# A change to a kernel

A Trainium2 kernel in raw Bass. Each change is traced through the code before it is run; then its result is given, and at the end why.

## The inputs

The reference program's inputs, by name, type and shape:

~~~text
L0_attn_x: float32 [16, 512, 256]
L0_attn_Wq: float32 [256, 256]
L0_attn_bq: float32 [256]
L0_attn_Wk: float32 [256, 256]
L0_attn_bk: float32 [256]
L0_attn_Wv: float32 [256, 256]
L0_attn_bv: float32 [256]
L0_attn_gamma: float32 [256]
L0_attn_beta: float32 [256]
L0_ffn_router_w: float32 [8, 256]
L0_ffn_experts_bias: float32 [8]
L0_ffn_w1: float32 [8, 256, 512]
L0_ffn_w3: float32 [8, 256, 512]
L0_ffn_w2: float32 [8, 512, 256]
L0_ffn_sw1: float32 [1, 256, 512]
L0_ffn_sw3: float32 [1, 256, 512]
L0_ffn_sw2: float32 [1, 512, 256]
~~~

## The kernel

This version passes the check below. Parts that the changes do not touch are left out, as marked.

~~~python
from contextlib import ExitStack
import concourse.bass as bass
from concourse import mybir
ALU = mybir.AluOpType
ACT = mybir.ActivationFunctionType
AX_X = mybir.AxisListType.X
F32 = mybir.dt.float32
R32 = mybir.dt.float32r
BF16 = mybir.dt.bfloat16
U32 = mybir.dt.uint32
I32 = mybir.dt.int32
P = 128
HIGH_BITS = 0xFFFFF000
MASKED = -float(2**32)
INFINITE = 2.0**127
# ... lines 16 to 22 left out
def await_(engine, sem, count):
    if not isinstance(count, int) or count > 0:
        engine.wait_ge(sem, count)
def chain(engine, sem, per_batch):
    at = [0, 0]
    def begin(batch):
        at[:] = [batch, 0]
    def mark(ins):
        at[1] += 1
        ins.then_inc(sem, 1)
    def link(ins):
        mark(ins)
        engine.wait_ge(sem, at[0] * per_batch + at[1])
    def end():
        assert at[1] == per_batch, tuple(at)
    return begin, mark, link, end
def attention_phase(nc, t, part_dram, xn_dram, expert_rows, plan):
    B, S, C = t["x"].shape
    H = 16
    D = C // H
    NT = S // P
    NC = C // P
# ... lines 45 to 59 left out
    with ExitStack() as ctx:
        def sb(name, shape, dt=F32):
            return ctx.enter_context(nc.sbuf_tensor(name, shape, dt))
# ... lines 63 to 75 left out
        wqk = [sb(f"wqk_{s}", [P, NC, 2 * NC, P], R32) for s in "hl"]
        wv = [sb(f"wv_{s}", [P, NC, C + E], R32) for s in "hl"]
        x_sb, xn = sb("x_sb", [P, NT, C]), sb("xn", [P, NT, C])
        ln_a, ln_q, ln_t = sb("ln_a", [P, NT, C]), sb("ln_q", [P, NT, C]), sb("ln_t", [P, NT, C])
        lanes = sb("lanes", [P, NT, 16])
        brow, browp = ln_q[0:1, 0:2].rearrange("p t c -> p (t c)"), ln_q[0:1, 2:4].rearrange("p t c -> p (t c)")
# ... lines 82 to 87 stand in the diff
        xhl = sb("xhl", [P, 2, NC, S], R32)
        qf, r1 = sb("qf", [P, 2 * NC, S]), sb("r1", [P, 2 * NC, S])
        parts = sb("parts", [P, 3, 2 * NC, S], BF16)
        tri = r1[:, 0, 0:P]
        vtmp = sb("vtmp", [P, NT, C])
        q_aug = [sb(f"q_aug{i}", [P, H, S], BF16) for i in range(2)]
# ... lines 94 to 105 left out
        both, bothb = sb("both", [P, GT, E]), sb("bothb", [P, GT + 1, E], BF16)
# ... lines 107 to 109 left out
        trib, ones = sb("trib", [P, P], BF16), sb("ones", [P, P], BF16)
        chunk_at_i, chunk_at = sb("chunk_at_i", [P, CHUNKS], I32), sb("chunk_at", [P, CHUNKS])
        after = sb("after", [P, CHUNKS, E - 1])
        chunk_f = sb("chunk_f", [P, 2, CHUNKS])
        s_ps = [ps(f"s_ps{i}", [P, S]) for i in range(2)]
        st_ps = [ps(f"st_ps{i}", [P, S]) for i in range(2)]
# ... lines 116 to 130 stand in the diff
            [sem(f"{n}{i}") for i in range(2)] for n in (
                "qk_written", "aug_loaded", "nm_ready", "neg_ps", "neg_out", "neg_stored", "neg_loaded", "row_in",
                "scattered"))
        AUG_DMAS = 2 * NPAIR + 2
        s_units = []
        for half_ in range(2):
# ... lines 137 to 148 left out
        first_unit = {(g, j): min(u for u, v in enumerate(st_units) if v[:2] == (g, j))
                      for g in range(GROUPS) for j in range(NT)}
        last_unit = {(g, j): max(u for u, v in enumerate(st_units) if v[:2] == (g, j))
                     for g in range(GROUPS) for j in range(NT)}
        NPV = GROUPS * NT
        AT_NEG = (26, 2)
# ... lines 155 to 176 stand in the diff
        AT_RANK_LAST = 10
        AT_SLOT_LAST = (12, 13)
        AT_TABLE = (15, 17, 19)
        def group_at(i):
            return (i - 2) // GB if i >= 2 and (i - 2) % GB == 0 and i < B else None
        def scattered_in(i):
# ... lines 183 to 194 left out
        def _(sp):
# ... lines 196 to 201 left out
                sp.dma_start(x_sb[:], t["x"][b].rearrange("(t p) c -> p t c", p=P)).then_inc(x_in, 16)
            load_x(0)
            for dst, src in ((bv_b, t["bv"]), (rbias_b, t["rb"])):
                sp.dma_start(dst[:], src.rearrange("(a n) -> a n", a=1).to_broadcast([P, src.shape[0]])
                             ).then_inc(rows_in, 16)
            sp.dma_start(rw_sb[:], t["rw"]).then_inc(rows_in, 16)
# ... lines 208 to 214 stand in the diff
                await_(sp, xn_stored, 16 * (b + 1))
                sp.dma_start(xrow[:, b % 2], xn_dram[b].rearrange("(t p) c -> p t c", p=P)).then_inc(row_in[b % 2], 16)
            def fill_ends():
                await_(sp, table_ready, 1)
                for k in range(2):
                    await_(sp, scattered[k], 16 * 2 * NT * (B // 2))
# ... lines 221 to 225 left out
            def store_parts(b, tt):
# ... lines 227 to 229 left out
                for w in range(2):
                    await_(sp, b2_done, 2 * NC * b + 2 * tt + w + 1)
                    sp.dma_start(part_scr[w, :, tt].rearrange("a r n -> r a n"),
                                 parts[:, :, tt + NC * w, :]).then_inc(qk_written[tt], 16)
            def store_masks(b):
                await_(sp, mk_out, b + 1)
# ... lines 236 to 254 left out
            def body(i, par, tail, attend, maxima, project, norm):
                if maxima:
                    await_(sp, st_scored, NU * i)
# ... lines 258 to 261 left out
                if project:
                    store_norm(i + 2)
                if norm and (not isinstance(i, int) or i + 4 < B):
                    await_(sp, a_ready, i + 4)
                    load_x(i + 4)
                if project:
# ... lines 268 to 270 left out
                if tail:
                    await_(sp, o_normed, GROUPS * i)
                    sp.dma_start(part_dram[i - 1].rearrange("(t p) c -> p t c", p=P), y[:]).then_inc(y_stored, 16)
                if project:
                    if attend:
                        await_(sp, st_scored, NU * i + NU2)
# ... lines 277 to 288 left out
            await_(sp, xn_stored, 16 * B)
            await_(sp, y_stored, 16 * B)
        @block.gpsimd
        def _(pool):
# ... lines 293 to 298 left out
            gp.affine_select(out=identf[:], in_=identf[:], compare_op=ALU.is_equal, fill=0.0, base=0,
                             pattern=[[-1, P]], channel_multiplier=1).then_inc(consts, 1)
            gp.affine_select(out=cmaskf[:, 0], in_=cmaskf[:, 0], compare_op=ALU.is_ge, fill=MASKED, base=0,
                             pattern=[[-1, P]], channel_multiplier=1).then_inc(consts, 1)
            gp.affine_select(out=cmaskf[:, 1], in_=cmaskf[:, 1], compare_op=ALU.is_ge, fill=MASKED, base=0,
# ... lines 304 to 321 left out
            def second(b, k):
                u = TILE_ORDER[k]
                await_(pool, qf_ready, 2 * NC * b + k + 1)
                gp.tensor_tensor(r1[:, u], qf[:, u], parts[:, 0, u], ALU.subtract).then_inc(r1_done, 1)
            def third(b, k):
                u = TILE_ORDER[k]
                await_(pool, b1_done, 2 * NC * b + k + 1)
                gp.tensor_tensor(parts[:, 2, u], r1[:, u], parts[:, 1, u], ALU.subtract).then_inc(b2_done, 1)
            quot_begin, _, quot, quot_end = chain(pool, chain_quot, 5)
            def quotient(b):
                quot_begin(b)
                wide = [P, NT, C]
                high_root, low_root, minus_reciprocal = (
                    sm[:, k].rearrange("p (t o) -> p t o", o=1).to_broadcast(wide) for k in (DH, DL, NRD))
                product = r1[:, 0:2].rearrange("p a (t c) -> p (a t) c", c=C)
                await_(pool, q_ready, b + 1)
                await_(pool, b1_done, 2 * NC * b)
                quot(gp.tensor_tensor(ln_t[:], ln_q[:], high_root, ALU.mult))
                quot(gp.tensor_tensor(ln_t[:], ln_t[:], ln_a[:], ALU.subtract))
                quot(gp.tensor_tensor(product, ln_q[:], low_root, ALU.mult))
                quot(gp.tensor_tensor(ln_t[:], ln_t[:], product, ALU.add))
                quot(gp.tensor_tensor(product, ln_t[:], minus_reciprocal, ALU.mult))
                quot_end()
                await_(pool, xn_stored, 16 * b)
                await_(pool, xt_ps, NC * b)
                gp.tensor_tensor(xn[:], ln_q[:], product, ALU.add).then_inc(normed, 1)
            await_(pool, rows_in, 16 * 5)
            def body(i, par, tail, attend, maxima, project, norm):
                for b in scattered_in(i):
                    scatter(b)
                if project:
# ... lines 353 to 355 left out
                if project:
                    third(i + 2, 1)
                if norm:
                    await_(pool, v1_ready, i + 4)
                    gp.tensor_tensor(sm[:, 2], sm[:, 1], half[:], ALU.pow).then_inc(s1_ready, 1)
                if project:
                    second(i + 2, 2)
                if project:
# ... lines 364 to 370 left out
        def _(act):
            fn = nc.scalar.activation
            def exps(b, u):
                g, j, h, heads = st_units[u]
                w = S - P * j
                await_(act, st_scored, NU * b + u + 1)
                if u == first_unit[g, j]:
                    await_(act, pv_done, NPV * b + NT * g + j - 1)
                fn(pT[:, j % 2, h:h + heads, 0:w], unit_view(st_ps[u % 2], heads, w), ACT.Exp).then_inc(exp_done, 1)
            def copy_out(b, g):
                await_(act, pv_done, NPV * b + NT * (g + 1))
                await_(act, o_ps, GROUPS * b + g - 1)
                fn(oTs[:, g % 2], oT[g % 2][:], ACT.Copy).then_inc(ot_copied, 1)
            def copy_neg(b, tt):
                await_(act, neg_ps[tt], b + 1)
                await_(act, neg_stored[tt], 16 * b)
                fn(negT[:, tt], misc[1][0:2 * HH, 0:S // 2].bitcast(BF16), ACT.Copy).then_inc(neg_out[tt], 1)
            def x_high(b, c):
                await_(act, xt_ps, NC * b + c + 1)
                fn(xhl[:, 0, c], misc[1 - c][:], ACT.Copy).then_inc(xh_done, 1)
            def tile_out(b, k):
                u = TILE_ORDER[k]
                await_(act, qk_ps, 2 * NC * b + k + 1)
                if k == 0:
                    await_(act, b2_done, 2 * NC * b)
                await_(act, qk_written[k // 2], 32 * b)
# ... lines 397 to 402 stand in the diff
                    if attend:
                        exps(i, s)
                    if s == AT_COPY[3] and tail:
                        copy_out(i - 1, 3)
                    if s == AT_NEG_OUT[1] and attend:
                        copy_neg(i, 1)
                    if s == AT_RELU and maxima:
                        await_(act, v_out, NT * (i + 2))
                        await_(act, pv_done, NPV * i)
                        fn(v_aug[1 - par][:, :, :, 0:D], vtmp[:].rearrange("p t (h d) -> p t h d", h=H),
                           ACT.Relu).then_inc(vaug_done, 1)
                    if s in AT_X and project:
# ... lines 415 to 420 stand in the diff
                        await_(act, mk_ps, i + 3)
                        await_(act, mk_stored, 16 * (i + 2))
                        fn(mkT[:], misc[1][0:2 * NT, 0:P // 2].bitcast(BF16), ACT.Copy).then_inc(mk_out, 1)
                    if s == AT_COPY[1] and attend:
                        copy_out(i, 1)
                    if s == AT_NEG_OUT[0] and maxima:
                        copy_neg(i + 1, 0)
                    if s == AT_SQUARE and norm:
                        await_(act, a_ready, i + 4)
                        fn(ln_t[:], ln_a[:], ACT.Square).then_inc(sq_done, 1)
# ... lines 431 to 434 left out
        def _(dve):
            vec = nc.vector
            _, setup_mark, setup, _ = chain(dve, setup_sem, 0)
# ... lines 438 to 455 left out
            for a in range(2):
                for c in range(NC):
                    src = wst[:, a, c].rearrange("p (t h d) -> p t d h", t=NC, h=HT)
                    hi, lo = (w[:, c, NC * a:NC * (a + 1)].rearrange("p t (d h) -> p t d h", h=HT) for w in wqk)
                    for tt in range(NC):
                        setup(vec.tensor_copy(hi[:, tt], src[:, tt]))
                        setup_mark(vec.tensor_tensor(lo[:, tt], src[:, tt], hi[:, tt].bitcast(F32), ALU.subtract))
            setup(vec.tensor_copy(wv[0][:, :, 0:C], wst[:, 2]))
            setup(vec.tensor_tensor(wv[1][:, :, 0:C], wst[:, 2], wv[0][:, :, 0:C].bitcast(F32), ALU.subtract))
# ... lines 465 to 469 left out
            await_(dve, rw_ps, 1)
            rwp = misc[0][:, 0:NC * E].rearrange("p (c e) -> p c e", c=NC)
            setup(vec.tensor_copy(wv[0][:, :, C:C + E], rwp))
            vec.tensor_tensor(wv[1][:, :, C:C + E], rwp, wv[0][:, :, C:C + E].bitcast(F32), ALU.subtract
                              ).then_inc(rw_cut, 1)
# ... lines 475 to 481 stand in the diff
                t1 = tree1[:].rearrange("p t (a b) -> p t a b", b=4)
                do(vec.tensor_tensor(t1[:, :, 0], v[:, :, 0], v[:, :, 1], ALU.add))
                do(vec.tensor_tensor(t1[:, :, 1], v[:, :, 2], v[:, :, 3], ALU.add))
                fold4(t1[:, :, 0], t1[:, :, 1], final, do)
            def fold4(a, b, final, do):
                do(vec.tensor_tensor(tree2[:], a, b, ALU.add))
                t2 = tree2[:].rearrange("p t (a b) -> p t a b", b=2)
                do(vec.tensor_tensor(tree3[:], t2[:, :, :, 0], t2[:, :, :, 1], ALU.add))
                do(vec.tensor_tensor(final, tree3[:, :, 0], tree3[:, :, 1], ALU.add))
            def ln_mean(b):
                ln_begin(b)
                await_(dve, x_in, 16 * (b + 1))
                ln(vec.tensor_reduce(lanes[:], x_sb[:].rearrange("p t (k l) -> p t l k", l=16), AX_X, ALU.add))
            def ln_mean_fold(b):
# ... lines 496 to 501 stand in the diff
            def ln_var(b):
                await_(dve, sq_done, b + 1)
                ln(vec.tensor_reduce(lanes[:, :, 0:8], ln_t[:].rearrange("p t (w k) -> p t w k", k=C // 8), AX_X,
                                     ALU.add))
            def ln_var_fold(b):
                fold4(lanes[:, :, 0:4], lanes[:, :, 4:8], sm[:, SUM], ln)
                vec.tensor_scalar(sm[:, V1], sm[:, SUM], 1.0 / C, LN1_EPS, ALU.mult, ALU.add).then_inc(v1_ready, 1)
            s = [sm[:, k] for k in range(20)]
            def ln_root(b):
                await_(dve, s1_ready, b + 1)
                ln(vec.reciprocal(s[R0], s[S0]))
                ln(vec.tensor_tensor(s[Q1], s[V1], s[R0], ALU.mult))
                ln(vec.tensor_tensor(s[T1], s[Q1], s[S0], ALU.add))
                ln(vec.tensor_scalar(s[D1], s[T1], 0.5, None, ALU.mult))
                ln_mark(vec.reciprocal(s[R1], s[D1]))
                ln(vec.tensor_scalar(s[SH].bitcast(U32), s[D1].bitcast(U32), HIGH_BITS, None, ALU.bitwise_and))
            def ln_root_end(b):
                ln(vec.tensor_tensor(s[SL], s[D1], s[SH], ALU.subtract))
                ln(vec.tensor_tensor(s[REM], s[SH], s[SH], ALU.mult))
                ln(vec.tensor_tensor(s[T2], s[V1], s[REM], ALU.subtract))
                ln(vec.tensor_tensor(s[REM], s[SH], s[SL], ALU.mult))
                ln(vec.scalar_tensor_tensor(s[T3], s[REM], -2.0, s[T2], ALU.mult, ALU.add))
                ln(vec.tensor_tensor(s[T2], s[SL], s[SL], ALU.mult))
                ln(vec.tensor_tensor(s[REM], s[T3], s[T2], ALU.subtract))
                ln(vec.tensor_tensor(s[T3], s[REM], s[R1], ALU.mult))
                ln(vec.scalar_tensor_tensor(s[ROOT], s[T3], 0.5, s[D1], ALU.mult, ALU.add))
                ln_mark(vec.reciprocal(s[RD], s[ROOT]))
                ln(vec.tensor_scalar(s[DH].bitcast(U32), s[ROOT].bitcast(U32), HIGH_BITS, None, ALU.bitwise_and))
                ln_mark(vec.tensor_tensor(s[DL], s[ROOT], s[DH], ALU.subtract))
                ln(vec.tensor_scalar(s[NRD], s[RD], -1.0, None, ALU.mult))
            def ln_quotient(b):
                for i in range(NT):
                    last = vec.tensor_scalar(ln_q[:, i], ln_a[:, i], sm[:, RD, i:i + 1], None, ALU.mult)
                ln(last)
# ... lines 536 to 559 stand in the diff
                    await_(dve, vaug_done, b)
                bank = misc[V_BANK[q]]
                vec.tensor_tensor(vtmp[:, q], bank[:, 0:C], bv_b[:], ALU.add)
                vec.tensor_tensor(logits[:, b, q], bank[:, C:C + E], rbias_b[:], ALU.add).then_inc(v_out, 1)
            def row_maximum(b, u):
                q, h, heads, keys = s_units[u]
                await_(dve, s_scored, NU * b + u + 1)
                vec.tensor_reduce(mx[:, q, h:h + heads], unit_view(s_ps[u % 2], heads, keys), AX_X, ALU.max
                                  ).then_inc(s_max, 2)
            def minus_maxima(b, tt):
# ... lines 570 to 572 left out
                neg(vec.tensor_scalar(nm[:, tt, :, 0], m, -1.0, None, ALU.mult))
                vec.scalar_tensor_tensor(nm[:, tt, :, 1], m, -1.0, nm[:, tt, :, 0], ALU.mult, ALU.subtract
                                         ).then_inc(nm_ready[tt], 1)
            def normalise(b, g):
                await_(dve, o_ps, GROUPS * b + g + 1)
                await_(dve, o_normed, GROUPS * b + g)
                om = misc[O_BANK[g]][:].rearrange("p (t h e) -> p t h e", t=NT, h=GH)
                vec.tensor_tensor(rsum[:], om[:, :, :, D], mq[:, b].rearrange("p (t o) -> p t o", o=1).to_broadcast(
                    [P, NT, GH]), ALU.add).then_inc(chain_norm, 1)
                await_(dve, chain_norm, 2 * (GROUPS * b + g) + 1)
                vec.reciprocal(rsum[:], rsum[:]).then_inc(chain_norm, 1)
                await_(dve, chain_norm, 2 * (GROUPS * b + g) + 2)
                yg = y[:, :, GH * D * g:GH * D * (g + 1)].rearrange("p t (h d) -> p t h d", h=GH)
                vec.tensor_tensor(yg, om[:, :, :, 0:D], rsum[:].rearrange("p t (h o) -> p t h o", o=1).to_broadcast(
                    [P, NT, GH, D]), ALU.mult).then_inc(o_normed, 1)
            route_begin, _, route, route_end = chain(dve, chain_route, 16)
# ... lines 589 to 597 left out
            def best_value(g, a):
# ... lines 599 to 602 left out
                route(vec.tensor_reduce(best, group_scores(g, a), AX_X, ALU.max))
                route(vec.tensor_tensor(scan[:], group_scores(g, a), each(best), ALU.is_equal))
            def best_expert(g, a):
                route(vec.tensor_tensor(scan[:], scan[:], across(countdown[:]), ALU.mult))
                route(vec.tensor_reduce(first_of[:, a], scan[:], AX_X, ALU.max))
            def first_pick(g):
                route(vec.tensor_tensor(pick[:, 0], across(countdown[:]), each(first_of[:, 0]), ALU.is_equal))
                route(vec.scalar_tensor_tensor(both[:], pick[:, 0], LOWEST, group_scores(g, 0), ALU.mult, ALU.add))
            def second_pick(g):
                route(vec.tensor_tensor(pick[:, 1], across(countdown[:]), each(first_of[:, 1]), ALU.is_equal))
                vec.tensor_tensor(bothb[:, 0:GT], pick[:, 0], pick[:, 1], ALU.add).then_inc(both_ready, 1)
            def group_ranks(g):
                await_(dve, ranks_ready, g + 1)
                counts = misc[0][:, 0:(GT + 1) * E].rearrange("p (t e) -> p t e", e=E)
                route(vec.tensor_tensor(both[:], counts[:, 0:GT], across(carry[:]), ALU.add))
                vec.tensor_tensor(carry[:], counts[:, GT], carry[:], ALU.add).then_inc(ranks_read, 1)
                await_(dve, ranks_read, g + 1)
            def group_slots(g):
                for a in range(2):
                    route(vec.tensor_tensor(scan[:], pick[:, a], both[:], ALU.mult))
                    route(vec.tensor_reduce(plan["slot_f"][:, a, GT * g:GT * (g + 1)], scan[:], AX_X, ALU.add))
# ... lines 624 to 643 left out
            _, table_mark, table, _ = chain(dve, chain_table, 0)
            sizes, gaps = small[:, 2], plan["gaps"][:]
            def table_sizes():
                table_mark(vec.tensor_copy(carry_i[:], carry[:]))
                table(vec.tensor_scalar(small[:, 0], carry[:], float(S - 1), None, ALU.add))
# ... lines 649 to 652 left out
                table(vec.tensor_tensor(sizes, small[:, 0], region[:], ALU.subtract))
                table_mark(vec.tensor_scalar(gaps, sizes, -1.0, float(STRIDE), ALU.mult, ALU.add))
                table(vec.tensor_copy(small[:, 0], sizes))
            def table_ends():
                cur, reach = 0, 1
                while reach < E:
                    table_mark(vec.tensor_copy(small[:, 1 - cur, 0:reach], small[:, cur, 0:reach]))
                    table(vec.tensor_tensor(small[:, 1 - cur, reach:], small[:, cur, reach:],
                                            small[:, cur, 0:E - reach], ALU.add))
                    cur, reach = 1 - cur, 2 * reach
                assert cur == 1
            def table_chunks():
# ... lines 665 to 669 left out
                table(vec.tensor_reduce(chunk_f[:, 0], after[:], AX_X, ALU.add))
                table(vec.tensor_tensor(after[:], after[:], skips, ALU.mult))
                table(vec.tensor_reduce(chunk_f[:, 1], after[:], AX_X, ALU.add))
                table(vec.tensor_tensor(chunk_f[:, 1], chunk_f[:, 1], chunk_at[:], ALU.add))
# ... lines 674 to 676 left out
            def body(i, par, tail, attend, maxima, project, norm):
                for s in range(NU):
                    if maxima:
                        if s == 0:
                            neg_begin(i + 1)
                        row_maximum(i + 1, s)
                    if tail:
                        if s == AT_NORMALISE[3]:
                            normalise(i - 1, 3)
# ... lines 686 to 693 stand in the diff
                        minus_maxima(i + 1, s // NU2)
                    if group_at(i) is not None:
                        if project:
                            route_group(group_at(i), s, AT_BEST, AT_SLOT)
                        else:
                            route_group(group_at(i), s, AT_BEST_LAST, AT_SLOT_LAST)
# ... lines 700 to 705 left out
                            table_chunks()
                    if attend:
                        if s == AT_NORMALISE[0]:
                            await_(dve, y_stored, 16 * i)
                            normalise(i, 0)
                        if s == AT_NORMALISE[1]:
# ... lines 712 to 722 stand in the diff
                            ln_var(i + 3)
                        if s == AT_NORM[4]:
                            ln_var_fold(i + 3)
                        if s == AT_NORM[5]:
                            ln_root(i + 3)
                        if s == AT_NORM[6]:
                            ln_root_end(i + 3)
                        if s == AT_NORM[7]:
# ... lines 731 to 741 stand in the diff
        @block.tensor
        def _(pe):
            mm, tp = nc.tensor.matmul, nc.tensor.transpose
            await_(pe, consts_dve, 1)
            await_(pe, rows_in, 16 * 5)
            for c in range(NC):
# ... lines 748 to 759 left out
            def transposes(b, c):
                for i in range(NT):
                    last = tp(misc[1 - c][:, P * i:P * (i + 1)], xn[:, i, P * c:P * (c + 1)], identf[:])
                last.then_inc(xt_ps, 1)
            def project_tile(b, k):
                u = TILE_ORDER[k]
                for c in range(NC):
                    last = three(misc[K_BANK[k]][:], [w[:, c, u] for w in wqk], [xhl[:, a, c] for a in range(2)],
                                 c == 0, c == NC - 1)
                last.then_inc(qk_ps, 1)
            def values(b, q):
                for c in range(NC):
                    last = three(misc[V_BANK[q]][:, 0:C + E], [xhl[:, a, c, P * q:P * (q + 1)] for a in range(2)],
# ... lines 773 to 778 stand in the diff
                if u % NU2 == 0:
                    await_(pe, aug_loaded[u // NU2], 16 * AUG_DMAS * (b + 1))
                await_(pe, s_max, 2 * NU * b + 2 * (u - 1))
                q, h0, heads, keys = s_units[u]
                v = unit_view(s_ps[u % 2], heads, keys)
# ... lines 784 to 794 left out
            def column_scores(b, par, u):
                if u % NU2 == 0:
                    await_(pe, neg_loaded[u // NU2], 16 * (b + 1))
                await_(pe, exp_done, NU * b + u - 1)
# ... lines 799 to 805 left out
                last.then_inc(st_scored, 1)
            def weigh(b, par, g, j):
                if (g, j) == (0, 0):
                    await_(pe, vaug_done, b + 1)
                await_(pe, exp_done, NU * b + last_unit[g, j] + 1)
                if j == 0:
                    await_(pe, ot_copied, GROUPS * b + g - 1)
# ... lines 813 to 816 left out
                last.then_inc(pv_done, 1)
            def output_rows(b, g):
                await_(pe, ot_copied, GROUPS * b + g + 1)
                for i in range(NT):
                    last = tp(misc[O_BANK[g]][:, P * i:P * (i + 1)], oTs[:, g % 2, P * i:P * (i + 1)], identf[:])
                last.then_inc(o_ps, 1)
# ... lines 823 to 831 left out
            def body(i, par, tail, attend, maxima, project, norm):
                for s in range(NU):
                    b = i + 2
                    if s == AT_NEG[1] and attend:
                        if tail:
                            await_(pe, o_normed, GROUPS * i - 1)
# ... lines 838 to 840 left out
                    if s == AT_ROWS[3] and tail:
                        await_(pe, v_out, NT * (min(i + 2, B) if isinstance(i, int) else i + 2))
                        await_(pe, o_normed, GROUPS * i - 2)
                        if group_at(i - 1) is not None:
                            await_(pe, ranks_read, group_at(i - 1) + 1)
# ... lines 846 to 852 stand in the diff
                        if s == AT_X[1]:
                            await_(pe, o_normed, GROUPS * i)
                            transposes(b, 1)
                        if s == AT_K[0]:
                            await_(pe, xl_done, NC * (b + 1))
                            project_tile(b, 0)
# ... lines 859 to 871 stand in the diff
                            await_(pe, qf_ready, 2 * NC * b + 3)
                        await_(pe, o_normed, GROUPS * i)
                        if group_at(i) is not None and not project:
                            await_(pe, ranks_read, group_at(i) + 1)
# ... lines 876 to 882 stand in the diff
                        if s == AT_V[0]:
                            await_(pe, qf_ready, 2 * NC * b + 3)
                            await_(pe, o_normed, GROUPS * i + 1)
                            values(b, 0)
                        if s == AT_V[1]:
                            await_(pe, qf_ready, 2 * NC * b + 4)
                            await_(pe, neg_out[0], i + 2)
                            values(b, 1)
                    if s == AT_ROWS[1] and attend:
                        if project:
                            await_(pe, v_out, NT * b + 1)
                        await_(pe, o_normed, GROUPS * i + 1)
                        output_rows(i, 1)
                    if project:
# ... lines 897 to 899 left out
                        if s == AT_V[3]:
                            await_(pe, v_out, NT * b + 1)
                            await_(pe, o_normed, GROUPS * i + 2)
                            values(b, 3)
                    if s == AT_ROWS[2] and attend:
                        if project:
# ... lines 906 to 910 left out
                    if group_at(i) is not None and project and s == AT_RANK:
                        await_(pe, v_out, NT * (b + 1))
                        await_(pe, o_normed, GROUPS * i + 2)
                        ranks(group_at(i))
                    if group_at(i) is not None and not project and s == AT_RANK_LAST:
                        await_(pe, o_normed, GROUPS * i)
# ... lines 917 to 928 left out
def ffn_phase(nc, t, part_dram, xn_dram, expert_rows, plan, out):
    B, S, C = t["x"].shape
    E, _, HID = t["w1"].shape
    NT, NC, NH = S // P, C // P, HID // P
# ... lines 933 to 939 left out
    with ExitStack() as ctx:
        def sb(name, shape, dt=F32):
            return ctx.enter_context(nc.sbuf_tensor(name, shape, dt))
# ... lines 943 to 972 left out
        (w_high, w_low, xr_in, xt_ps, xh_done, xl_done, gu_ready, silu_done, h_done, hh_done, hl_done, y_ready, y_out,
         y_stored, stored, gate_chain, exp_ready, consts, final_chain, final_done, params_in, norm_in, res_in,
         sum_ready, res_ready, row_sums, mean_ready, centred, vs_done, out_chain, y_scaled, norm_read,
         norm_stored, placed) = [sem(n) for n in (
             "w_high w_low xr_in xt_ps xh_done xl_done gu_ready silu_done h_done hh_done hl_done y_ready y_out "
             "y_stored stored gate_chain exp_ready consts final_chain final_done params_in norm_in res_in "
# ... lines 979 to 1004 left out
        def _(sp):
            expert_reg = ctx.enter_context(sp.register("expert"))
            row_reg = ctx.enter_context(sp.register("row"))
            def load_w(k, par, w1, w3, w2):
                if not known(k) or k >= 2:
                    sp.wait_ge(w_low, (k - 1) * PIECES)
                for a, (w, parts) in enumerate(((w1, NC), (w3, NC), (w2, NH))):
                    sp.dma_start(w_raw[:, par, a].rearrange("p (c n) -> p c n", c=parts),
# ... lines 1013 to 1024 left out
            def load_x(n, src):
                if not known(n) or n:
                    sp.wait_ge(xt_ps, NC * n)
# ... lines 1028 to 1044 left out
            def store_result(r):
                sp.wait_ge(y_out, r + 1)
                sp.dma_start(expert_results[bass.ds(r * S, S), :].rearrange("(t p) c -> p t c", p=P), yo[:]
                             ).then_inc(y_stored, 16)
# ... lines 1049 to 1091 left out
        def _(pool):
# ... lines 1093 to 1097 left out
            gp.affine_select(out=ident[:], in_=ident[:], compare_op=ALU.is_equal, fill=0.0, base=0,
                             pattern=[[-1, P]], channel_multiplier=1).then_inc(consts, 1)
            def cut_low(k, par, pieces=range(PIECES)):
                for q in pieces:
                    high, low, raw = piece(q, par)
                    pool.wait_ge(w_high, k * PIECES + (q + 1))
                    gp.tensor_tensor(low, raw, high.bitcast(F32), ALU.subtract).then_inc(w_low, 1)
# ... lines 1105 to 1113 left out
            def norm_sum(pair):
                pool.wait_ge(norm_in, 32 * pair)
                gp.tensor_tensor(out_sum, out_sum, out_y, ALU.add).then_inc(sum_ready, 1)
            def norm_beta(pair):
                pool.wait_ge(res_in, 16 * pair)
                gp.tensor_tensor(out_res, out_res, beta_b[:].rearrange("p (o c) -> p o c", o=1).to_broadcast(
                    [P, NT, C]), ALU.add).then_inc(res_ready, 1)
            def norm_root(pair):
                pool.wait_ge(vs_done, pair)
                gp.tensor_tensor(outs[2], vs[:], fixed[:, 0], ALU.mult).then_inc(out_chain, 1)
                pool.wait_ge(out_chain, 8 * pair - 7)
                gp.tensor_tensor(outs[3], outs[2], fixed[:, 1], ALU.add).then_inc(out_chain, 1)
# ... lines 1126 to 1128 left out
                gp.tensor_tensor(outs[5], outs[4], outs[4], ALU.mult).then_inc(out_chain, 1)
                pool.wait_ge(out_chain, 8 * pair - 4)
                gp.tensor_tensor(outs[6], outs[5], outs[3], ALU.mult).then_inc(out_chain, 1)
                pool.wait_ge(out_chain, 8 * pair - 3)
                gp.tensor_tensor(outs[5], outs[6], fixed[:, 3], ALU.mult).then_inc(out_chain, 1)
                pool.wait_ge(out_chain, 8 * pair - 2)
                gp.tensor_tensor(outs[6], outs[5], fixed[:, 4], ALU.add).then_inc(out_chain, 1)
                pool.wait_ge(out_chain, 8 * pair - 1)
                gp.tensor_tensor(outs[8], outs[6], outs[4], ALU.mult).then_inc(out_chain, 1)
            def norm_end(pair):
# ... lines 1139 to 1141 left out
                gp.tensor_tensor(out_whole, out_y, out_res, ALU.add).then_inc(norm_read, 1)
# ... lines 1143 to 1156 left out
            pool.wait_ge(y_stored, 16 * CHUNKS)
# ... lines 1158 to 1160 left out
        def _(act):
            fn = nc.scalar.activation
            def cut_high(k, half, pieces):
                for q in pieces:
# ... lines 1165 to 1167 left out
                    fn(high, raw, ACT.Copy).then_inc(w_high, 1)
            def tile(n, par, m):
                act.wait_ge(gu_ready, NH * n + m + 1)
                fn(sil[:, m % 2], gu[m % 2][:, 0], ACT.Silu).then_inc(silu_done, 1)
                act.wait_ge(h_done, NH * n + m + 1)
                fn(hid[par][0][:, m], hf[:, m % 2], ACT.Copy).then_inc(hh_done, 1)
            def x_high(n, par):
                for c in range(NC):
                    act.wait_ge(xt_ps, NC * n + c + 1)
                    fn(xc[par][:, 0, c], xt[:, c], ACT.Copy).then_inc(xh_done, 1)
# ... lines 1178 to 1202 left out
            def norm_squares(pair):
                act.wait_ge(row_sums, pair)
                fn(outs[1], outs[0], ACT.Copy, scale=-1.0 / C).then_inc(mean_ready, 1)
                act.wait_ge(mean_ready, pair)
                for i in range(NT):
                    last = fn(junk[:, i], out_sum[:, i], ACT.Square, bias=sm2[:, 1, i:i + 1],
                              accum_out=vs[:, i:i + 1])
                last.then_inc(vs_done, 1)
            def copy_result(r):
                act.wait_ge(y_ready, r + 1)
                if not known(r) or r:
                    act.wait_ge(y_stored, 16 * r)
                fn(yo[:], yp[:], ACT.Copy).then_inc(y_out, 1)
            def norm_scale(pair):
                act.wait_ge(centred, pair)
                act.wait_ge(out_chain, 8 * pair)
                for i in range(NT):
                    last = fn(out_y[:, i], out_y[:, i], ACT.Copy, scale=sm2[:, 8, i:i + 1])
                last.then_inc(y_scaled, 1)
            act.wait_ge(gate_chain, 1)
            fn(gate[:, 1], gate[:, 0], ACT.Exp).then_inc(exp_ready, 1)
# ... lines 1224 to 1228 left out
        def _(dve):
            vec = nc.vector
            _, _, link, _ = chain(dve, gate_chain, 0)
            def tile(n, par, m):
# ... lines 1233 to 1235 left out
                vec.tensor_tensor(hf[:, m % 2], sil[:, m % 2], gu[m % 2][:, 1], ALU.mult).then_inc(h_done, 1)
                dve.wait_ge(hh_done, NH * n + m + 1)
                vec.tensor_tensor(hid[par][1][:, m], hf[:, m % 2], hid[par][0][:, m].bitcast(F32), ALU.subtract
                                  ).then_inc(hl_done, 1)
            def x_low(n, par):
                for c in range(NC):
                    dve.wait_ge(xh_done, NC * n + c + 1)
                    vec.tensor_tensor(xc[par][:, 1, c], xt[:, c], xc[par][:, 0, c].bitcast(F32), ALU.subtract
                                      ).then_inc(xl_done, 1)
            def add_shared(c):
# ... lines 1246 to 1248 left out
                vec.tensor_tensor(at, yp[:], at, ALU.add).then_inc(y_out, 1)
            def norm_centre(pair):
                dve.wait_ge(sum_ready, pair)
                vec.tensor_reduce(outs[0], out_sum, AX_X, ALU.add).then_inc(row_sums, 1)
                dve.wait_ge(mean_ready, pair)
                for i in range(NT):
                    last = vec.scalar_tensor_tensor(out_y[:, i], out_sum[:, i], sm2[:, 1, i:i + 1], gamma_b[:],
                                                    ALU.add, ALU.mult)
# ... lines 1257 to 1264 left out
            def complete(c, k):
# ... lines 1266 to 1270 left out
                for i in range(NT):
                    at = acc[:, c % ACC, i]
                    last = vec.scalar_tensor_tensor(at, got[:, c % GOT, k, i],
                                                    gate[:, 3 + k, NT * c + i:NT * c + i + 1], at,
                                                    ALU.mult, ALU.add)
# ... lines 1276 to 1289 left out
            link(vec.tensor_tensor(gate[:, 0], plan["best"][:, 1], plan["best"][:, 0], ALU.subtract))
            dve.wait_ge(exp_ready, 1)
            link(vec.tensor_scalar(gate[:, 2], gate[:, 1], 1.0, None, ALU.add))
            link(vec.reciprocal(gate[:, 3], gate[:, 2]))
            link(vec.tensor_tensor(gate[:, 4], gate[:, 1], gate[:, 3], ALU.mult))
            x_low(0, 0)
            at = plan["slot_f"][:]
            for e in range(1, E):
                link(vec.tensor_scalar(passed[:], plan["slot_f"][:], float(region_rows(B * S, S) * e),
                                       plan["gaps"][:, e - 1:e], ALU.is_ge, ALU.mult))
                link(vec.tensor_tensor(place_f[:], at, passed[:], ALU.subtract))
# ... lines 1301 to 1309 left out
        def _(pe):
            mm, tp = nc.tensor.matmul, nc.tensor.transpose
            PRODUCTS = ((0, 0), (0, 1), (1, 0))
            def transposes(n):
                pe.wait_ge(xr_in, 16 * (n + 1))
                if not known(n) or n:
                    pe.wait_ge(xl_done, NC * n)
                for c in range(NC):
                    for i in range(NT):
                        last = tp(xt[:, c, P * i:P * (i + 1)], xr[:, i, P * c:P * (c + 1)], ident[:])
                    last.then_inc(xt_ps, 1)
# ... lines 1321 to 1343 left out
            def routed_step(r, par, begins, ends):
                pe.wait_ge(w_low, PIECES * r + 4)
                pe.wait_ge(xl_done, NC * (r + 1))
# ... lines 1347 to 1353 left out
            def shared_step(n, par, c):
                wpar = CHUNKS % 2
                pe.wait_ge(w_low, PIECES * (CHUNKS + 1))
                pe.wait_ge(xl_done, NC * (n + 1))
# ... lines 1358 to 1368 left out
def program(nc, t, out):
    B, S, C = t["x"].shape
    E, NT = t["rw"].shape[0], S // P
# ... lines 1372 to 1403 left out
~~~

## The check

Each version is built for the chip and then run in the instruction-level simulator with its race detector on. The run must end, and the outputs must be finite and agree with the reference within bounds. A version can fail by a data race, a semaphore race, a deadlock, NaN or inf, wrong values, a read of memory that it has not written, or a refusal by the build. The simulator fills memory that was never written with NaN and refuses most reads of bytes that still belong to an earlier tile.

## Change 1, to the kernel above

~~~diff
--- before.py
+++ after.py
@@ -82,6 +82,8 @@
         rw_sb = ln_t[0:E, 0]
         tree1, tree2, tree3 = sb("tree1", [P, NT, 8]), sb("tree2", [P, NT, 4]), sb("tree3", [P, NT, 2])
         sm = sb("sm", [P, 20, NT])
+        mlanes, msum = sb("mlanes", [P, NT, 16]), sb("msum", [P, NT])
+        mtree1, mtree2, mtree3 = sb("mtree1", [P, NT, 8]), sb("mtree2", [P, NT, 4]), sb("mtree3", [P, NT, 2])
         msk, mq = sb("msk", [P, NT]), sb("mq", [P, B, NT])
         mk = sb("mk", [P, 2, NT], BF16)
         mkT = sb("mkT", [2 * NT, P], BF16)
@@ -116,15 +118,15 @@
         misc = [ps(f"misc{i}", [P, 512]) for i in range(2)]
         oT = [ps(f"oT{i}", [P, 512]) for i in range(2)]
         (w_in, rows_in, consts, consts_dve, w_cut, rw_ps, rw_cut, setup_sem, bcol_ps, bcol_ok, pads, x_in,
-         a_ready, sq_done, v1_ready, s1_ready, xn_ready, xt_ps, xh_done, xl_done, xn_stored, cleared,
+         a_ready, sq_done, v1_ready, s1_ready, mk_ready, xt_ps, xh_done, xl_done, xn_stored, cleared,
          qk_ps, qf_ready, r1_done, b1_done, b2_done, v_ps, v_out, vaug_done, mk_ps, mk_out,
          mk_stored, s_scored, s_max, st_scored, exp_done, pv_done, ot_copied, o_ps, o_normed,
-         y_stored, chain_ln, chain_neg, chain_norm, chain_quot, q_ready, normed,
+         y_stored, chain_ln, chain_neg, chain_norm, chain_quot, chain_mask, q_ready, normed,
          both_ready, ranks_ready, ranks_read, routes_ready, table_ready, chain_route, chain_table, filled) = [sem(n) for n in (
              "w_in rows_in consts consts_dve w_cut rw_ps rw_cut setup_sem bcol_ps bcol_ok pads x_in a_ready "
-             "sq_done v1_ready s1_ready xn_ready xt_ps xh_done xl_done xn_stored cleared qk_ps "
+             "sq_done v1_ready s1_ready mk_ready xt_ps xh_done xl_done xn_stored cleared qk_ps "
              "qf_ready r1_done b1_done b2_done v_ps v_out vaug_done mk_ps mk_out mk_stored s_scored s_max "
-             "st_scored exp_done pv_done ot_copied o_ps o_normed y_stored chain_ln chain_neg chain_norm chain_quot "
+             "st_scored exp_done pv_done ot_copied o_ps o_normed y_stored chain_ln chain_neg chain_norm chain_quot chain_mask "
              "q_ready normed both_ready ranks_ready ranks_read routes_ready table_ready chain_route chain_table "
              "filled").split()]
         qk_written, aug_loaded, nm_ready, neg_ps, neg_out, neg_stored, neg_loaded, row_in, scattered = (
@@ -155,22 +157,23 @@
         AT_ROWS = (22, 29, 37, 4)
         AT_X = (5, 7)
         AT_K = (10, 11, 15, 17)
-        AT_MASK = 13
+        AT_MASK = 20
         AT_V = (26, 27, 31, 32)
         AT_COPY = (14, 24, 34, 0)
         AT_NEG_OUT = (24, 1)
         AT_RELU = 4
-        AT_SQUARE = 9
+        AT_SQUARE = 8
         AT_NORMALISE = (23, 29, 40, 5)
         AT_X_LOW = (5, 8)
-        AT_SECOND = (11, 13, 17, 23)
+        AT_SECOND = (12, 14, 19, 22)
         AT_V_OUT = (26, 28, 31, 33)
-        AT_NORM = (1, 2, 3, 14, 15, 18, 20, 24, 26, 41, 42)
+        AT_NORM = (35, 37, 2, 11, 12, 18, 20, 25, 27)
+        AT_MASKS = (13, 14, 16)
         K_BANK, V_BANK, O_BANK = (1, 0, 0, 1), (0, 1, 1, 0), (0, 0, 1, 0)
         S0, V1, R0, Q1, T1, D1, R1, SH, SL, REM, T2, T3, ROOT, RD, NRD, DH, DL, SUM, MEAN = (
             2, 1, 0, 3, 4, 5, 6, 7, 8, 9, 10, 11, 12, 13, 14, 15, 16, 17, 18)
         TILE_ORDER = [t_ + NC * w for t_ in range(NC) for w in range(2)]
-        AT_BEST = (4, 6, 9, 10, 12, 16)
+        AT_BEST = (0, 1, 3, 30, 31, 33)
         AT_RANK = 36
         AT_SLOT = (38, 39)
         AT_BEST_LAST = (2, 3, 4, 5, 6, 7)
@@ -208,7 +211,7 @@
             sp.dma_start(brow[:, 0:C], t["bq"].rearrange("(a n) -> a n", a=1)).then_inc(rows_in, 16)
             sp.dma_start(brow[:, C:2 * C], t["bk"].rearrange("(a n) -> a n", a=1)).then_inc(rows_in, 16)
             def store_norm(b):
-                await_(sp, xn_ready, b + 1)
+                await_(sp, normed, b + 1)
                 sp.dma_start(xn_dram[b].rearrange("(t p) c -> p t c", p=P), xn[:]).then_inc(xn_stored, 16)
             def fetch(b):
                 await_(sp, scattered[b % 2], 16 * 2 * NT * (b // 2))
@@ -397,6 +400,10 @@
                 scale = float(D) ** -0.5 if u < NC else 1.0
                 fn(parts[:, 0, u], misc[K_BANK[k]][:], ACT.Relu, bias=bcol[:, u:u + 1], scale=scale)
                 fn(qf[:, u], misc[K_BANK[k]][:], ACT.Relu, bias=bcol[:, u:u + 1], scale=scale).then_inc(qf_ready, 1)
+            def second_part(b, k):
+                await_(act, r1_done, 2 * NC * b + k + 1)
+                u = TILE_ORDER[k]
+                fn(parts[:, 1, u], r1[:, u], ACT.Copy).then_inc(b1_done, 1)
             await_(act, bcol_ok, 1)
             def body(i, par, tail, attend, maxima, project, norm):
                 for s in range(NU):
@@ -415,6 +422,8 @@
                         x_high(i + 2, AT_X.index(s))
                     if s in AT_K and project:
                         tile_out(i + 2, AT_K.index(s))
+                    if s in AT_SECOND and project:
+                        second_part(i + 2, AT_SECOND.index(s))
                     if s == AT_COPY[0] and attend:
                         copy_out(i, 0)
                     if s == AT_MASK and project:
@@ -475,7 +484,7 @@
             await_(dve, bcol_ps, 1)
             vec.tensor_scalar(bcol[:, 0:NC], misc[1][:, 0:NC], float(D) ** -0.5, None, ALU.mult)
             vec.tensor_copy(bcol[:, NC:2 * NC], misc[1][:, NC:2 * NC]).then_inc(bcol_ok, 1)
-            ln_begin, ln_mark, ln, ln_end = chain(dve, chain_ln, 40)
+            ln_begin, ln_mark, ln, ln_end = chain(dve, chain_ln, 31)
             neg_begin, _, neg, neg_end = chain(dve, chain_neg, 2)
             def fold(src16, final, do):
                 v = src16.rearrange("p t (a b) -> p t a b", b=4)
@@ -496,6 +505,7 @@
                 fold(lanes[:], sm[:, SUM], ln)
             def ln_centre(b):
                 ln(vec.tensor_scalar(sm[:, MEAN], sm[:, SUM], 1.0 / C, None, ALU.mult))
+                await_(dve, normed, b)
                 for i in range(NT):
                     last = vec.tensor_scalar(ln_a[:, i], x_sb[:, i], sm[:, MEAN, i:i + 1], None, ALU.subtract)
                 last.then_inc(a_ready, 1)
@@ -536,24 +546,28 @@
             def ln_quotient_bits(b):
                 vec.tensor_scalar(ln_q[:].bitcast(U32), ln_q[:].bitcast(U32), HIGH_BITS, None, ALU.bitwise_and
                                   ).then_inc(q_ready, 1)
+            mask_begin, mask_mark, mask, mask_end = chain(dve, chain_mask, 9)
             def ln_masks(b):
+                mask_begin(b)
                 await_(dve, normed, b + 1)
-                ln(vec.tensor_reduce(lanes[:], xn[:].rearrange("p t (k l) -> p t l k", l=16), AX_X, ALU.add))
+                mask(vec.tensor_reduce(mlanes[:], xn[:].rearrange("p t (k l) -> p t l k", l=16), AX_X, ALU.add))
+            def ln_masks_fold(b):
+                v, t1, t2 = (x[:].rearrange("p t (a b) -> p t a b", b=w) for x, w in ((mlanes, 4), (mtree1, 4), (mtree2, 2)))
+                mask(vec.tensor_tensor(t1[:, :, 0], v[:, :, 0], v[:, :, 1], ALU.add))
+                mask(vec.tensor_tensor(t1[:, :, 1], v[:, :, 2], v[:, :, 3], ALU.add))
+                mask(vec.tensor_tensor(mtree2[:], t1[:, :, 0], t1[:, :, 1], ALU.add))
+                mask(vec.tensor_tensor(mtree3[:], t2[:, :, :, 0], t2[:, :, :, 1], ALU.add))
+                mask(vec.tensor_tensor(msum[:], mtree3[:, :, 0], mtree3[:, :, 1], ALU.add))
             def ln_masks_end(b):
-                fold(lanes[:], sm[:, SUM], ln)
-                ln(vec.tensor_scalar(msk[:], sm[:, SUM], 0.0, None, ALU.not_equal))
+                mask(vec.tensor_scalar(msk[:], msum[:], 0.0, None, ALU.not_equal))
                 await_(dve, mk_ps, b)
-                ln_mark(vec.tensor_scalar(mq[:, b], msk[:], 0.0, INFINITE, ALU.is_equal, ALU.mult))
-                ln_mark(vec.tensor_scalar(mk[:, 0], msk[:], 1.0, None, ALU.mult))
-                vec.tensor_scalar(mk[:, 1], msk[:], 1.0, -MASKED, ALU.subtract, ALU.mult).then_inc(xn_ready, 1)
+                mask_mark(vec.tensor_scalar(mq[:, b], msk[:], 0.0, INFINITE, ALU.is_equal, ALU.mult))
+                mask_mark(vec.tensor_scalar(mk[:, 0], msk[:], 1.0, None, ALU.mult))
+                vec.tensor_scalar(mk[:, 1], msk[:], 1.0, -MASKED, ALU.subtract, ALU.mult).then_inc(mk_ready, 1)
             def x_low(b, c):
                 await_(dve, xh_done, NC * b + c + 1)
                 vec.tensor_tensor(xhl[:, 1, c], misc[1 - c][:], xhl[:, 0, c].bitcast(F32), ALU.subtract
                                   ).then_inc(xl_done, 1)
-            def second_part(b, k):
-                await_(dve, r1_done, 2 * NC * b + k + 1)
-                u = TILE_ORDER[k]
-                vec.tensor_copy(parts[:, 1, u], r1[:, u]).then_inc(b1_done, 1)
             def values_out(b, q):
                 await_(dve, v_ps, NT * b + q + 1)
                 if q == 0:
@@ -686,8 +700,6 @@
                     if project:
                         if s in AT_X_LOW:
                             x_low(i + 2, AT_X_LOW.index(s))
-                        if s in AT_SECOND:
-                            second_part(i + 2, AT_SECOND.index(s))
                         if s in AT_V_OUT:
                             values_out(i + 2, AT_V_OUT.index(s))
                     if maxima and s in (NU2 - 1, NU - 1):
@@ -712,11 +724,10 @@
                             normalise(i, 1)
                         if s == AT_NORMALISE[2]:
                             normalise(i, 2)
+                    if i == -3 and s == 0:
+                        ln_mean(0)
+                        ln_mean_fold(0)
                     if norm:
-                        if s == AT_NORM[0]:
-                            ln_mean(i + 3)
-                        if s == AT_NORM[1]:
-                            ln_mean_fold(i + 3)
                         if s == AT_NORM[2]:
                             ln_centre(i + 3)
                         if s == AT_NORM[3]:
@@ -731,11 +742,20 @@
                             ln_quotient(i + 3)
                         if s == AT_NORM[8]:
                             ln_quotient_bits(i + 3)
-                        if s == AT_NORM[9]:
-                            ln_masks(i + 3)
-                        if s == AT_NORM[10]:
-                            ln_masks_end(i + 3)
                             ln_end()
+                    if 0 <= i + 4 < B:
+                        if s == AT_NORM[0]:
+                            ln_mean(i + 4)
+                        if s == AT_NORM[1]:
+                            ln_mean_fold(i + 4)
+                    if project:
+                        if s == AT_MASKS[0]:
+                            ln_masks(i + 2)
+                        if s == AT_MASKS[1]:
+                            ln_masks_fold(i + 2)
+                        if s == AT_MASKS[2]:
+                            ln_masks_end(i + 2)
+                            mask_end()
                 if maxima:
                     neg_end()
             iterations(dve, body)
@@ -773,6 +793,7 @@
                                  [w[:, c] for w in wv], c == 0, c == NC - 1)
                 last.then_inc(v_ps, 1)
             def mask_rows(b):
+                await_(pe, mk_ready, b + 1)
                 tp(misc[1][0:2 * NT, 0:P // 2].bitcast(BF16), mk[:].rearrange("p a t -> p (a t)"), identb[:]
                    ).then_inc(mk_ps, 1)
             def row_scores(b, par, u):
@@ -846,7 +867,7 @@
                         output_rows(i - 1, 3)
                     if project:
                         if s == AT_X[0]:
-                            await_(pe, xn_ready, b + 1)
+                            await_(pe, normed, b + 1)
                             await_(pe, neg_out[1], i + 1)
                             await_(pe, v_out, NT * b)
                             transposes(b, 0)
@@ -859,13 +880,13 @@
                         if s == AT_K[1]:
                             project_tile(b, 1)
                         if s == AT_MASK:
-                            await_(pe, qf_ready, 2 * NC * b + 1)
+                            await_(pe, qf_ready, 2 * NC * b + 4)
                             mask_rows(b)
                         if s == AT_K[2]:
                             await_(pe, qf_ready, 2 * NC * b + 2)
                             project_tile(b, 2)
                         if s == AT_K[3]:
-                            await_(pe, mk_out, b + 1)
+                            await_(pe, qf_ready, 2 * NC * b + 1)
                             project_tile(b, 3)
                     if s == AT_ROWS[0] and attend:
                         if project:
@@ -876,7 +897,7 @@
                         output_rows(i, 0)
                     if s == AT_NEG[0] and maxima:
                         if project:
-                            await_(pe, qf_ready, 2 * NC * b + 4)
+                            await_(pe, mk_out, b + 1)
                         await_(pe, neg_out[1], i + 1)
                         maxima_rows(i + 1, 0)
                     if project:
~~~

### Trace

1. The diff in order.
 - New SBUF tiles `mlanes`, `msum`, `mtree1..3`: about 120 B per partition at `NT` = 4, so no space sum is needed.
 - Semaphore `xn_ready` becomes `mk_ready`; `chain_mask` is added.
 - Slots move: `AT_MASK` 13→20, plus `AT_SQUARE`, `AT_SECOND`, `AT_NORM`, `AT_BEST`; `AT_MASKS` is new.
 - SP `store_norm` waits on `normed`.
 - `second_part` (reads `r1`, writes `parts[:,1]`, increments `b1_done`) moves from DVE to ACT.
 - The `ln` chain goes 40→31 and a `mask` chain of 9 appears; `ln_centre` waits on `normed`.
 - The mean of batch i+4 runs at slots 35 and 37; the masks of i+2 run at 13, 14 and 16.
 - PE: `mask_rows` waits on `mk_ready`; `transposes` waits on `normed`; the mask waits for `qf_ready` +4; `project_tile(b, 3)` waits for `qf_ready` +1 instead of `mk_out`; `maxima_rows` waits on `mk_out` instead of `qf_ready` +4.

2. Chain counts. `ln`: mean 1, fold 5, MEAN 1, var 1, var fold 3, root 6, root end 13, quotient 1, total 31. `mask`: reduce 1, fold 5, `msk` 1, two marks, total 9. `ln_end` at slot 27 precedes `ln_mean(i + 4)` at slot 35, which resets `at`. The asserts hold.

3. Does the early mean hang? At i = -3 slot 0, `ln_mean(0)` needs `x_in` 16, from SP's first `load_x(0)`. At slot 35, `ln_mean(1)` needs 32. SP issues `load_x(1)` after `a_ready` 1, produced at DVE slot 2. In a middle trip, the printed SP waits before the load are `st_scored` NU*i and `normed` i+3, both met by previous-body work. SP lines 258 to 261 are left out. At i+4 = B neither the load nor the mean is issued. No cycle in the printed lines.

4. Are the LayerNorm buffers reused safely? `ln_centre(b)` now has `await_(dve, normed, b)`, so `quotient(b-1)` has finished with `ln_a`, `ln_t`, `ln_q` and DH, DL, NRD. `Square` follows through `a_ready`. SUM is written at slot 37 for the next body; the masks use `msum`, and the V1 read was finished before `s1_ready` came back. Closed.

5. `xn`: could `quotient(i+3)` overwrite it under the DVE mask reduce of i+2? The reduce at slot 13 is linked on `chain_mask`, and `q_ready` for i+3 is incremented at slot 27 on DVE. Pool waits for `q_ready` i+4 before its writes. The SP store and PE transposes are covered by `xn_stored` and `xt_ps`. Closed.

6. `second_part` on ACT. It writes bf16 to SBUF with Copy, a function the Trainium skill's ScalarE page lists as filler in every table set. It waits for `r1_done` k+1. Tile k's old `parts` were released by `tile_out(k)`'s `qk_written` and, at k = 0, by `b2_done`. Slots: tiles at 10, 11, 15, 17; second parts at 12, 14, 19, 22. For k = 2 at slot 19, Pool must pass `v1_ready` (DVE slot 12), which needs `sq_done` (ACT slot 8): no cycle. `quotient` waits for all of `b1_done` before using `r1[:, 0:2]`. Closed.

7. Routing at slots 0 to 33: `both_ready` comes at slot 33, before PE's `ranks` at 36. The body of `route_group` is left out; nothing printed contradicts the order.

8. `misc[1]`, steady trip. Slot 5 holds transpose c=0; slot 10 tile 0; slot 17 tile 3, whose +1 wait covers ACT's read of tile 0. Slot 20 holds the mask, after `qf_ready` +4 and `mk_ready` (DVE slot 16). `maxima_rows(i+1, 0)` at 26 waits for `mk_out` b+1. `values(b, 1)` at 27 waits for `neg_out[0]` i+2, incremented by a copy that follows those maxima. With `maxima` true, the ACT mask read therefore precedes slot 27's write.

9. First projecting trip, i = -2, b = 0. What orders the same bank there? `maxima` works on batch i+1 = -1, so it is false, and so is `attend`; the `iterations` lines are left out, but these flags guard `row_maximum(i + 1, s)` and `exps(i, s)`, which have no batch below 0.
 - PE slot 20: `tp(misc[1][0:2 * NT, 0:P // 2].bitcast(BF16), ...)` raises `mk_ps` to 1.
 - ACT slot 20: `fn(mkT[:], misc[1][0:2 * NT, 0:P // 2].bitcast(BF16), ACT.Copy).then_inc(mk_out, 1)` reads after `mk_ps`.
 - PE slot 22 and the slot 26 maxima are skipped, and the only changed wait on `mk_out` is inside that block.
 - PE slot 26: `values(0, 0)` waits for `qf_ready` 3 and writes `misc[0]`.
 - PE slot 27: `await_(pe, qf_ready, 2 * NC * b + 4)` wants 4; `await_(pe, neg_out[0], i + 2)` has count 0, so `await_` emits nothing. Then `values(0, 1)` writes `misc[V_BANK[1]][:, 0:C + E]` = `misc[1]`.

10. Does `qf_ready` 4 cover the mask copy? ACT increments it in `tile_out(0, 3)` at slot 17, before the copy at slot 20, so it says nothing about that copy. PE met 4 already before `mask_rows`. No PE wait from slot 20 to 27 depends on anything ACT does after slot 17. The old `await_(pe, mk_out, b + 1)` before tile 3 was unconditional on `maxima`; it is gone.

11. The accesses overlap in partitions 0 to 7 and the first 64 fp32 columns: an ACT read and a TensorE write in one bank and quadrant. The Trainium skill's PSUM page says this pair needs a semaphore by bank and quadrant, since the hardware does not arbitrate. Timing may let the copy finish first, but nothing orders it.

12. Weighing: counts, deadlock paths and LayerNorm reuse hold. The missing `mk_out` order at i = -2 exists on every schedule for a detector that follows semaphores. Forecast: a data race on `misc[1]` between the ACT mask copy and `values(0, 1)`.

Verdict before the run: it fails with a data race (chance of passing: 7 in 100).

### Result

The version failed with a data race.

~~~text
PsumBankConflict: PSUM bank conflict (core 0): Activation READ(misc1) and the earlier PE WRITE(misc1) both use PSUM bank 5, partitions 0-31, and nothing orders them: the earlier instruction is PE instruction #51 and engine Activation is only synchronized with PE instructions through #39.
Prior Instruction I-8712 :  PE Matmult out=[dt.float32@misc1_set:[[512, 128], [1, 264]]] in=[dt.float32r@wv_h_set+264:[[528, 128], [1, 264]], dt.float32r@xhl_set+1664:[[2048, 128], [1, 128]]] start_tensor_calc=False stop_tensor_calc=True tile_size=(128, 128) tile_position=(0, 0)  update:S[v_ps]++1
Current Instruction I-2125 : ACT Activation wait:S[mk_ps]>=1 out=[dt.bfloat16@mkT_set:[[128, 8], [1, 128]]] in=[dt.bfloat16@misc1_set:[[1024, 8], [1, 128]], 0, 1, 0] func=ActivationFunctionType.Copy  update:S[mk_out]++1
~~~

## Trying a fix

Steps 9 and 10 found this fault. PE #51 is the last product of `values(0, 1)`, 264 columns into `misc1`; the unordered reader is the `mkT` copy, and Activation knows PE only through #39. The slot 27 write needs `mk_out` b+1 whatever `maxima` is.

~~~diff
--- before.py
+++ after.py
@@ -909,4 +909,5 @@
                             await_(pe, qf_ready, 2 * NC * b + 4)
                             await_(pe, neg_out[0], i + 2)
+                            await_(pe, mk_out, b + 1)
                             values(b, 1)
                     if s == AT_ROWS[1] and attend:
~~~

PE now holds `values(b, 1)` until the mask copy has completed, also at i = -2. In later projecting trips slot 26 already required the same count. ACT reaches that copy at slot 20 from `mk_ps`, `mk_stored` and earlier tile work, none of it behind PE slot 27, so no cycle appears. The slots between write only `misc[0]`. The remaining risk is a second fault in left-out lines or in the moved routing and mean slots. Chance of passing: 86 in 100.

The patched version passed the check.

The run confirms that the added wait cures the fault in the simulator; the patched version was not run on a chip. It gives up only the illegal overlap at i = -2, and later trips have already met the count. "The slots between write only `misc[0]`" is false: with `maxima`, `maxima_rows(i + 1, 0)` writes `misc[1]` at slot 26. One unconditional projecting wait before that block would also serve.

## Why change 1 failed

The deciding rule is on the skill's PSUM page: accesses of two engines to one bank and quadrant must be ordered. Before the change, the unconditional wait on `mk_out` before tile 3 protected the later write of `values(b, 1)`. A chip can be harmed (not run): an overlap can give a collision error and wrong read data, and a late copy reads value sums as the mask.

The trace in hindsight. The forecast of the trace was right. Steps 9 to 11 decided it.

Step 1 is false: "about 120 B per partition at `NT` = 4". The tiles take 256 + 16 + 128 + 64 + 32 = 496 B; the conclusion that growth is small stands.

The recounts of 31 and 9 hold. Step 9 inferred that `maxima` is false from left-out `iterations` lines; the report supports it. Step 3 leaned on left-out SP lines and step 7 on the unseen `route_group`; the patched version keeps both arrangements and passed, which clears them for the simulator only.

To carry over. When a wait that frees a PSUM bank moves into a block guarded by another loop flag, run the iterations where that flag is false and find what then orders the next write to the bank. A count the reader's engine reached before its read does not do so.
